# A change to a kernel

A Trainium2 kernel in Tile for eight cores. Each change is traced through the code before it is run; then its result is given, and at the end why.

## The inputs

From the reference program:

~~~python
kernel_name = 'mk_xattn_ffn_d1_seqx_r8_46d296'
~~~

The reference program's inputs, by name, type and shape, before any split over the cores:

~~~text
x: bfloat16 [4, 256, 128]
ctx_1024: bfloat16 [4, 1601, 128]
L0_xattn_Wq: bfloat16 [128, 128]
L0_xattn_bq: bfloat16 [128]
L0_xattn_Wk: bfloat16 [128, 128]
L0_xattn_bk: bfloat16 [128]
L0_xattn_Wv: bfloat16 [128, 128]
L0_xattn_bv: bfloat16 [128]
L0_ffn_router_weight: bfloat16 [8, 128]
L0_ffn_router_bias: bfloat16 [8]
L0_ffn_gate_up_proj: bfloat16 [8, 128, 512]
L0_ffn_gate_up_bias: bfloat16 [8, 512]
L0_ffn_down_proj: bfloat16 [8, 256, 128]
L0_ffn_down_bias: bfloat16 [8, 128]
~~~

## The kernel

This version passes the check below.

~~~python
import math
import concourse.bass as bass
from concourse import mybir
from concourse.masks import make_identity
from concourse.replica_groups import get_cc_xor_peer_info
BF = mybir.dt.bfloat16
F32 = mybir.dt.float32
ALU = mybir.AluOpType
ACT = mybir.ActivationFunctionType
AX = mybir.AxisListType
ET = mybir.EngineType
P = 128
NK = 1601
NB = 13
TAIL = NK - 12 * P
NA = 6
WA = NA * P
WB = NK - WA
E = 8
SCALE = 1.0 / (128.0 ** 0.5)
ALPHA = 1.702
LIMIT = 7.0
CAP = LIMIT / (1.0 + math.exp(-ALPHA * LIMIT))
def input_shard_spec():
    return {
        "x": (("core_a", "core_b"), "hbm", None),
        "ctx_1024": (("core_a", "core_b"), None, None),
    }
def perm(ap):
    return ap.rearrange("p (q t) -> p t q", t=2)
def kernel(tc, ins, outs):
    nc = tc.nc
    ins = {k: v.ap() if hasattr(v, "ap") and callable(v.ap) else v[:] for k, v in ins.items()}
    out = outs[0][:]
    out_v = out.rearrange("b (q t) d -> q b (t d)", t=2)
    with (
        tc.sbuf_pool(name="sb", bufs=1) as sb,
        tc.tile_pool(name="wk", bufs=2) as wk,
        tc.psum_pool(name="pa", bufs=1) as pa,
    ):
        every = sb.tile([P, 4, 2, P], BF, name="every")
        mine = sb.tile([P, P], BF, name="mine")
        engines = {ET.PE, ET.Activation, ET.DVE, ET.Pool, ET.SP}
        with tc.manual_schedule(engines=engines):
            t = loads(tc, nc, ins, sb, every)
        with tc.collective(
            replica_groups=[list(range(8))], shared_outs=[every[:]], sems=1
        ) as cc:
            (recv,) = cc.sems
            with tc.manual_schedule(engines=engines):
                body(tc, nc, t, sb, wk, pa, mine)
            for arm in tc.SwitchCoreId([ET.Pool], n=128):
                rank = arm.logical % 8
                base = arm.logical - rank
                if rank == 0:
                    inc = 2 * sum(
                        bin(get_cc_xor_peer_info(base + r, r).peer_dma_mask).count("1")
                        for r in range(1, 8)
                    )
                    cc.wait_entry_barrier(synchronizes=[every[:]])
                    for t in range(2):
                        nc.gpsimd.tensor_copy(
                            every[0:64, 0, t, :], mine[64 * t : 64 * t + 64, :]
                        )
                    cc.wait_inc(recv, inc, acquire=[every[:]])
                else:
                    info = get_cc_xor_peer_info(arm.logical, rank)
                    b, h = rank // 2, rank % 2
                    for t in range(2):
                        cc.remote_dma(
                            every[64 * h : 64 * h + 64, b, t, :],
                            mine[64 * t : 64 * t + 64, :],
                            remote_sem=recv,
                            pid=info.peer_pid,
                            routing_id=info.peer_routing_id,
                            dma_engine_mask=info.peer_dma_mask,
                        )
            nc.sync.dma_start(out=out_v, in_=every[:].rearrange("p b t d -> p b (t d)"))
class T:
    pass
def loads(tc, nc, ins, sb, every):
    t = T()
    def mk(name, shape, dt=BF):
        x = sb.tile(list(shape), dt, name=name)
        setattr(t, name, x)
        return x
    xt = mk("xt", (P, P))
    xp = mk("xp", (P, P))
    wq = mk("wq", (P, P))
    wkk = mk("wkk", (P, P))
    wv = mk("wv", (P, P))
    cx = [mk(f"cx{i}", (P, 4, P)) for i in range(3)]
    cxt = mk("cxt", (P, P))
    bk = mk("bk", (P, 1))
    bq = mk("bq", (P, 1))
    bvb = mk("bvb", (P, P))
    rw = mk("rw", (8, P))
    rbb = mk("rbb", (P, 8))
    gu = mk("gu", (P, E, 512))
    gub = mk("gub", (P, 256))
    dn = mk("dn", (P, E, 2, P))
    dnb = mk("dnb", (E, P))
    ident = mk("ident", (P, P))
    ctx = ins["ctx_1024"][0]
    cv = ctx[0 : 12 * P, :].rearrange("(p j) d -> p j d", j=12)
    xv = ins["x"][0].rearrange("(p t) d -> t p d", t=2)
    nc.gpsimd.dma_start(out=wkk[:], in_=ins["L0_xattn_Wk"])
    nc.sync.dma_start(out=xt[:], in_=ins["x"][0])
    nc.scalar.dma_start(out=wq[:], in_=ins["L0_xattn_Wq"])
    nc.scalar.preload_act_table_set("natural_log_exp_and_others")
    for i in range(3):
        nc.sync.dma_start(out=cx[i][:], in_=cv[:, 4 * i : 4 * i + 4, :])
    nc.sync.dma_start(out=cxt[0:TAIL, :], in_=ctx[12 * P : NK, :])
    nc.sync.dma_start(out=wv[:], in_=ins["L0_xattn_Wv"])
    zero = mk("zero", (P, 512))
    nc.vector.memset(zero[:], 0.0)
    nc.vector.memset(ident[:], 0.0)
    nc.vector.memset(every[:], 0.0)
    nc.vector.memset(gub[:], 0.0)
    nc.vector.memset(gub[32:33, :], 1.0)
    epst = mk("epst", (P, 1), F32)
    nc.vector.memset(epst[:], 1e-5)
    vv = mk("vv", (P, NB, P + 1))
    nc.vector.memset(vv[:, :, P : P + 1], 1.0)
    ecst = mk("ecst", (P, E), F32)
    nc.vector.memset(ecst[:], 2.718281828459045)
    sel8 = mk("sel8", (P, 8), F32)
    nc.vector.memset(sel8[:], 3.0e38)
    nc.gpsimd.affine_select(
        out=ident[:],
        in_=ident[:],
        compare_op=ALU.not_equal,
        fill=1.0,
        base=0,
        pattern=[[-1, P]],
        channel_multiplier=1,
    )
    with nc.allow_non_contiguous_dma(reason="bias columns"):
        nc.gpsimd.dma_start(out=bq[:], in_=ins["L0_xattn_bq"].rearrange("(p o) -> p o", o=1))
        nc.gpsimd.dma_start(out=bk[:], in_=ins["L0_xattn_bk"].rearrange("(p o) -> p o", o=1))
    nc.gpsimd.dma_start(
        out=bvb[:],
        in_=ins["L0_xattn_bv"].rearrange("(o d) -> o d", o=1).to_broadcast([P, P]),
    )
    nc.gpsimd.dma_start(
        out=rbb[:],
        in_=ins["L0_ffn_router_bias"].rearrange("(o d) -> o d", o=1).to_broadcast([P, 8]),
    )
    nc.sync.dma_start(out=xp[0:64, :], in_=xv[0])
    nc.sync.dma_start(out=xp[64:128, :], in_=xv[1])
    nc.sync.dma_start(out=rw[:], in_=ins["L0_ffn_router_weight"])
    nc.sync.dma_start(
        out=gub[0:16, :], in_=ins["L0_ffn_gate_up_bias"].rearrange("e (s n) -> (e s) n", n=256)
    )
    nc.sync.dma_start(out=dnb[:], in_=ins["L0_ffn_down_bias"])
    nc.sync.dma_start(out=gu[:], in_=ins["L0_ffn_gate_up_proj"].rearrange("e h n -> h e n"))
    nc.sync.dma_start(
        out=dn[:],
        in_=ins["L0_ffn_down_proj"].rearrange("e (i c) h -> i e c h", c=2),
    )
    mk("pid", (P, P))
    mk("sel", (P, 16))
    return t
def ln_stats(nc, wk, epst, xin, between=lambda: None):
    st = wk.tile([P, 6], F32, name="st")
    mv = wk.tile([P, 2], F32, name="mv")
    rs = wk.tile([P, 1], F32, name="rs")
    nc.vector.bn_stats(out=st[:], in_=xin)
    nc.vector.bn_aggr(out=mv[:], in_=st[:])
    nc.scalar.activation(rs[:], mv[:, 1:2], ACT.Ln, bias=epst)
    between()
    nc.scalar.activation(rs[:], rs[:], ACT.Exp, scale=-0.5)
    return mv, rs
def body(tc, nc, t, sb, wk, pa, mine):
    z, el, rl, rwT = attention(tc, nc, t, sb, wk, pa)
    experts(tc, nc, t, sb, wk, pa, mine, z, el, rl, rwT)
def bank(pool, name, dt=F32, shape=(P, 512), tag="a", bufs=3):
    return pool.tile(list(shape), dt, name=name, tag=tag, bufs=bufs)
def attention(tc, nc, t, sb, wk, pa):
    ident = t.ident
    vv, cx, zero = t.vv, (t.cx0, t.cx1, t.cx2), t.zero
    def col(name):
        return sb.tile([P, 1], F32, name=name)
    def warm(dst, n, w=P):
        for _ in range(n):
            nc.tensor.matmul(dst[:, 0:w], lhsT=zero[:, 0:P], rhs=zero[:, 0:w], start=True, stop=True)
    rwT = sb.tile([P, 8], BF, name="rwT")
    with tc.psum_pool(name="ps", bufs=1) as ps:
        dmy = ps.tile([P, 1024], F32, name="dmy", tag="s", bufs=2)
        warm(dmy, 5, 512)
        wq_ps = bank(pa, "wq_ps", BF)
        wk_ps = bank(pa, "wk_ps", BF)
        nc.tensor.transpose(wq_ps[:, 0:P], t.wq[:], ident[:])
        nc.tensor.transpose(wk_ps[:, 0:P], t.wkk[:], ident[:])
        wqT = sb.tile([P, P], BF, name="wqT")
        wkT = sb.tile([P, P], BF, name="wkT")
        mv1, rs1 = ln_stats(
            nc, wk, t.epst[:], t.xt[:], lambda: nc.scalar.copy(wqT[:], wq_ps[:, 0:P])
        )
        nc.scalar.copy(wkT[:], wk_ps[:, 0:P])
        xn = sb.tile([P, P], BF, name="xn")
        nc.vector.tensor_scalar(xn[:], t.xt[:], mv1[:, 0:1], rs1[:], ALU.subtract, ALU.mult)
        warm(dmy, 3)
        m_ps = bank(pa, "m_ps")
        nc.tensor.matmul(m_ps[:, 0:P], lhsT=wqT[:], rhs=wkT[:], start=True, stop=True)
        mg = sb.tile([P, P], BF, name="mg")
        nc.scalar.mul(mg[:], m_ps[:, 0:P], SCALE)
        xn_ps = bank(pa, "xn_ps", BF)
        nc.tensor.transpose(xn_ps[:, 0:P], xn[:], ident[:])
        pid = t.pid
        nc.vector.tensor_copy(pid[:].rearrange("p (t q) -> p t q", t=2), perm(ident[:]))
        xnT = sb.tile([P, P], BF, name="xnT")
        nc.vector.tensor_copy(xnT[:], xn_ps[:, 0:P])
        nc.tensor.matmul(dmy[:, 512:513], lhsT=wkT[:], rhs=t.bq[:], start=True, stop=True)
        b2 = col("b2")
        nc.scalar.mul(b2[:], dmy[:, 512:513], SCALE)
        cxT = sb.tile([P, NK], BF, name="cxT")
        t_ps = {}
        def ctx_T(i):
            tt = bank(pa, f"t_ps{i}", BF, (P, 1024))
            t_ps[i] = tt
            for j in range(4):
                nc.tensor.transpose(tt[:, j * P : (j + 1) * P], cx[i][:, j, :], ident[:])
            if i == 2:
                nc.tensor.transpose(
                    tt[:, 512 : 512 + TAIL], t.cxt[0:TAIL, :], ident[0:TAIL, 0:TAIL]
                )
        def ctx_E(eng, i):
            w = 512 if i < 2 else 512 + TAIL
            eng(cxT[:, 512 * i : 512 * i + w], t_ps[i][:, 0:w])
        ctx_T(0)
        ctx_E(nc.scalar.copy, 0)
        q_ps = bank(pa, "q_ps", tag="o", bufs=1)
        nc.tensor.matmul(q_ps[:, 0:P], lhsT=mg[:], rhs=xnT[:], start=True, stop=True)
        qT = sb.tile([P, P], BF, name="qT")
        nc.vector.tensor_scalar(qT[:], q_ps[:, 0:P], b2[:], None, ALU.add)
        ctx_T(1)
        ctx_E(nc.vector.tensor_copy, 1)
        nc.tensor.matmul(dmy[:, 513:514], lhsT=wqT[:], rhs=t.bk[:], start=True, stop=True)
        g = sb.tile([P, 1], BF, name="g")
        nc.scalar.mul(g[:], dmy[:, 513:514], SCALE)
        bqs = sb.tile([P, 1], BF, name="bqs")
        nc.scalar.mul(bqs[:], t.bq[:], SCALE)
        s_a = ps.tile([P, 1024], F32, name="s_a", tag="s", bufs=2)
        s_b = ps.tile([P, 1024], F32, name="s_b", tag="s", bufs=2)
        def score(tt, o, lo, hi):
            nc.tensor.matmul(
                tt[:, o : o + hi - lo], lhsT=qT[:], rhs=cxT[:, lo:hi], start=True, stop=True
            )
        def v_block(i):
            v_ps = bank(pa, f"v_ps{i}", F32, (P, 4, P))
            m = 4 if i < 3 else 1
            n = P if i < 3 else TAIL
            for j in range(m):
                k = 4 * i + j
                nc.tensor.matmul(
                    v_ps[0:n, j, :],
                    lhsT=cxT[:, k * P : k * P + n],
                    rhs=t.wv[:],
                    start=True,
                    stop=True,
                )
            return lambda: nc.scalar.copy(vv[0:n, 4 * i : 4 * i + m, 0:P], v_ps[0:n, 0:m, :])
        score(s_a, 0, 0, 512)
        ctx_T(2)
        ctx_E(nc.vector.tensor_copy, 2)
        score(s_a, 512, 512, WA)
        nc.tensor.matmul(q_ps[:, 256:257], lhsT=xnT[:], rhs=g[:], start=True, stop=False)
        nc.tensor.matmul(
            q_ps[:, 256:257], lhsT=bqs[:].to_broadcast([P, P]), rhs=t.bk[:], start=False, stop=True
        )
        v_block(0)()
        score(s_b, 0, WA, WA + 512)
        score(s_b, 512, WA + 512, NK)
        cp, cm = col("cp"), col("cm")
        nc.vector.tensor_scalar(cp[:], q_ps[:, 256:257], 100.0, None, ALU.add)
        nc.vector.tensor_scalar(cm[:], q_ps[:, 256:257], -100.0, None, ALU.add)
        v_block(1)()
        nmA, negA = col("nmA"), col("negA")
        nc.vector.tensor_reduce(out=nmA[:], in_=s_a[:, 0:WA], axis=AX.X, op=ALU.max, negate=True)
        nc.vector.tensor_scalar(negA[:], nmA[:], cp[:], cm[:], ALU.min, ALU.max)
        rw_ps = bank(pa, "rw_ps", BF)
        nc.tensor.transpose(rw_ps[:, 0:8], t.rw[:], ident[0:8, 0:8])
        v_ev2 = v_block(2)
        v_ev3 = v_block(3)
        xb = sb.tile([P, P], F32, name="xb")
        nc.gpsimd.tensor_tensor(out=xb[:], in0=t.xp[:], in1=t.bvb[:], op=ALU.add)
        pr = sb.tile([P, NK], BF, name="pr")
        lowA, low, fA = col("lowA"), col("low"), col("fA")
        nc.scalar.copy(rwT[:], rw_ps[:, 0:8])
        nc.scalar.activation(pr[:, 0:512], s_a[:, 0:512], ACT.Exp, bias=negA[:])
        nc.scalar.activation(lowA[:], cp[:], ACT.Exp, bias=negA[:], scale=-1.0)
        nc.scalar.activation(pr[:, 512:WA], s_a[:, 512:WA], ACT.Exp, bias=negA[:])
        v_ev2()
        nmB, nmx, negm = col("nmB"), col("nmx"), col("negm")
        nc.vector.tensor_reduce(out=nmB[:], in_=s_b[:, 0:WB], axis=AX.X, op=ALU.max, negate=True)
        nc.vector.tensor_tensor(nmx[:], nmA[:], nmB[:], ALU.min)
        nc.vector.tensor_scalar(negm[:], nmx[:], cp[:], cm[:], ALU.min, ALU.max)
        pT = sb.tile([P, NB, P], BF, name="pT")
        p_ps = {}
        def clampP(lo, hi, lw):
            nc.vector.tensor_scalar(pr[:, lo:hi], pr[:, lo:hi], 1.0, lw[:], ALU.min, ALU.max)
        def p_T(a, b, idt):
            tt = bank(pa, f"p_ps{a}", BF, (P, 4, P))
            p_ps[a] = tt
            for j in range(a, b):
                n = P if j < 12 else TAIL
                nc.tensor.transpose(tt[0:n, j - a, :], pr[:, j * P : j * P + n], idt[:])
        def p_E(eng, a, b):
            n = TAIL if a == 12 else P
            eng(pT[0:n, a:b, :], p_ps[a][0:n, 0 : b - a, :])
        o_ps = bank(pa, "o_ps", tag="o", bufs=1)
        def o_mm(a, b, off, start):
            for j in range(a, b):
                n = P if j < 12 else TAIL
                nc.tensor.matmul(
                    o_ps[:, off : off + P + 1],
                    lhsT=pT[0:n, j, :],
                    rhs=vv[0:n, j, :],
                    start=(start and j == a),
                    stop=(j == NA - 1 or j == NB - 1),
                )
        clampP(0, 512, lowA)
        p_T(0, 4, ident)
        clampP(512, WA, lowA)
        p_T(4, 6, ident)
        nc.scalar.activation(pr[:, WA : WA + 512], s_b[:, 0:512], ACT.Exp, bias=negm[:])
        nc.scalar.activation(fA[:], negA[:], ACT.Exp, bias=negm[:], scale=-1.0)
        nc.gpsimd.tensor_tensor(out=low[:], in0=lowA[:], in1=fA[:], op=ALU.mult)
        p_E(nc.vector.tensor_copy, 0, 4)
        o_mm(0, 4, 0, True)
        nc.scalar.activation(pr[:, WA + 512 : NK], s_b[:, 512:WB], ACT.Exp, bias=negm[:])
        p_E(nc.scalar.copy, 4, 6)
        v_ev3()
        o_mm(4, 6, 0, False)
        clampP(WA, WA + 512, low)
        p_T(6, 10, pid)
        clampP(WA + 512, NK, low)
        dfA = sb.tile([P, P], BF, name="dfA")
        nc.vector.tensor_scalar(dfA[:], pid[:], fA[:], None, ALU.mult)
        p_T(12, 13, pid)
        p_T(10, 12, pid)
        oa = sb.tile([P, P + 1], BF, name="oa")
        nc.scalar.copy(oa[:], o_ps[:, 0 : P + 1])
        p_E(nc.scalar.copy, 12, 13)
        p_E(nc.vector.tensor_copy, 6, 10)
        p_E(nc.scalar.copy, 10, 12)
        nc.tensor.matmul(
            o_ps[:, 256 : 256 + P + 1], lhsT=dfA[:], rhs=oa[:], start=True, stop=False
        )
        o_mm(6, 10, 256, False)
        for j in (12, 10, 11):
            n = P if j < 12 else TAIL
            nc.tensor.matmul(
                o_ps[:, 256 : 256 + P + 1],
                lhsT=pT[0:n, j, :],
                rhs=vv[0:n, j, :],
                start=False,
                stop=(j == 11),
            )
        z = sb.tile([P, P], F32, name="z")
        el = col("el")
        l_ps = o_ps[:, 256 + P : 257 + P]
        nc.vector.scalar_tensor_tensor(
            z[:], xb[:], l_ps, o_ps[:, 256 : 256 + P], ALU.mult, ALU.add
        )
        rl = col("rl")
        nc.vector.tensor_scalar(el[:], l_ps, l_ps, 1e-5, ALU.mult, ALU.mult)
        nc.vector.reciprocal(rl[:], l_ps)
    return z, el, rl, rwT
def experts(tc, nc, t, sb, wk, pa, mine, z, el, rl, rwT):
    ident, gu, gub, dn, dnb, sel = t.ident, t.gu, t.gub, t.dn, t.dnb, t.sel
    nc.gpsimd.tensor_copy(sel[:], ident[:, 0:16])
    nc.gpsimd.memset(sel[32:33, :].rearrange("p (e s) -> p e s", s=2)[:, :, 1:2], 1.0)
    mv2, rs2 = ln_stats(nc, wk, el[:], z[:])
    x2 = sb.tile([P, P], F32, name="x2")
    nc.gpsimd.tensor_tensor(out=x2[:], in0=z[:], in1=rl[:].to_broadcast([P, P]), op=ALU.mult)
    nc.scalar.preload_act_table_set("silu_and_others")
    hn = sb.tile([P, P], BF, name="hn")
    nc.vector.tensor_scalar(hn[:], z[:], mv2[:, 0:1], rs2[:], ALU.subtract, ALU.mult)
    with tc.psum_pool(name="pm", bufs=1, reuse_waits="tile") as pm:
        G, U = {}, {}
        def gu_bias(g):
            G[g] = pm.tile([P, 2, 2, P], F32, name="G", tag="G", bufs=2)
            U[g] = pm.tile([P, 2, 2, P], F32, name="U", tag="U", bufs=2)
            for half, gt in ((0, G[g]), (1, U[g])):
                for c in range(2):
                    nc.tensor.matmul(
                        gt[:, :, c, :],
                        lhsT=gub[:].rearrange("p (i c) -> p c i", c=2)[:, c, :],
                        rhs=sel[:]
                        .rearrange("p (e s) -> p s e", s=2)[:, half, 2 * g : 2 * g + 2]
                        .unsqueeze(2)
                        .to_broadcast([P, 2, P]),
                        start=(c == 0),
                        stop=False,
                        skip_group_check=True,
                    )
        def gu_mm(g, half):
            gt = (G, U)[half][g]
            for k in range(2):
                w = gu[:, 2 * g + k, 256 * half : 256 * half + 256].rearrange(
                    "p (i c) -> p c i", c=2
                )
                for c in range(2):
                    nc.tensor.matmul(
                        gt[:, k, c, :],
                        lhsT=w[:, c, :],
                        rhs=hT[:],
                        start=False,
                        stop=(k == 1 and c == 1),
                        skip_group_check=True,
                    )
        acc_ps = bank(pa, "acc_ps", tag="o", bufs=1)
        hT_ps = bank(pa, "hT_ps", BF)
        gu_bias(0)
        gu_bias(1)
        nc.tensor.transpose(hT_ps[:, 0:P], hn[:], ident[:])
        hT = sb.tile([P, P], BF, name="hT")
        nc.vector.tensor_copy(hT[:], hT_ps[:, 0:P])
        lg_ps = bank(pa, "lg_ps")
        gu_mm(0, 0)
        nc.tensor.matmul(lg_ps[:, 0:8], lhsT=hT[:], rhs=rwT[:], start=True, stop=True)
        gu_mm(0, 1)
        gu_mm(1, 0)
        gu_mm(1, 1)
        wr = sb.tile([P, 8], F32, name="wr")
        wrb = sb.tile([P, 8], BF, name="wrb")
        lg = sb.tile([P, 8], F32, name="lg")
        top = sb.tile([P, 8], F32, name="top")
        mk = sb.tile([P, 8], F32, name="mk")
        zz = sb.tile([P, 8], F32, name="zz")
        ez = sb.tile([P, 8], F32, name="ez")
        ezm = sb.tile([P, 8], F32, name="ezm")
        se = sb.tile([P, 1], F32, name="se")
        rse = sb.tile([P, 1], F32, name="rse")
        def router_a():
            nc.vector.tensor_tensor(lg[:], lg_ps[:, 0:8], t.rbb[:], ALU.add)
            nc.vector.max(top[:], lg[:])
            nc.gpsimd.tensor_tensor(
                out=zz[:], in0=lg[:], in1=top[:, 0:1].to_broadcast([P, 8]), op=ALU.subtract
            )
            nc.gpsimd.tensor_tensor(out=ez[:], in0=t.ecst[:], in1=zz[:], op=ALU.pow)
        def router_m():
            nc.vector.tensor_copy(t.sel8[:, 0:2], top[:, 0:2])
            nc.vector.match_replace(mk[:], t.sel8[:], lg[:], 3.2e38)
        def router_b():
            nc.vector.tensor_reduce(out=se[:], in_=ez[:], axis=AX.X, op=ALU.add)
            nc.vector.scalar_tensor_tensor(ezm[:], mk[:], 3.1e38, ez[:], ALU.is_ge, ALU.mult)
            nc.vector.reciprocal(rse[:], se[:])
            nc.vector.tensor_scalar(wr[:], ezm[:], rse[:], None, ALU.mult)
            nc.gpsimd.tensor_copy(wrb[:], wr[:])
        sg, up, y = {}, {}, {}
        def silu(g):
            sg[g] = wk.tile([P, 2, 2, P], BF, name="sg", bufs=4)
            nc.scalar.activation(sg[g][:], G[g][:], ACT.Silu, scale=ALPHA)
        def upcopy(g):
            up[g] = wk.tile([P, 2, 2, P], BF, name="up", bufs=4)
            nc.scalar.copy(up[g][:], U[g][:])
        def upclip(g):
            src = up.get(g)
            if src is None:
                up[g] = wk.tile([P, 2, 2, P], BF, name="up", bufs=4)
                src = U[g]
            nc.vector.tensor_scalar(up[g][:], src[:], LIMIT + 1, 1 - LIMIT, ALU.min, ALU.max)
        def glu(g):
            nc.vector.tensor_scalar(sg[g][:], sg[g][:], ALPHA * CAP, 1.0 / ALPHA, ALU.min, ALU.mult)
        def act(g, eng=nc.vector):
            eng.tensor_tensor(out=up[g][:], in0=up[g][:], in1=sg[g][:], op=ALU.mult)
        def down(g, dst=None):
            if dst is None:
                y[g] = bank(pa, f"y{g}", F32, (P, 4, P))
            for k in range(2):
                for c in range(2):
                    nc.tensor.matmul(
                        y[g][:, k, :] if dst is None else dst,
                        lhsT=up[g][:, k, c, :],
                        rhs=dn[:, 2 * g + k, c, :],
                        start=(c == 0 and dst is None),
                        stop=(c == 1 and (dst is None or k == 1)),
                        skip_group_check=dst is not None,
                    )
        yw = sb.tile([P, 6, P], BF, name="yw")
        def scale_y(e):
            nc.scalar.mul(yw[:, e, :], y[e // 2][:, e % 2, :], wr[:, e : e + 1])
        def add_y(e):
            nc.tensor.matmul(
                acc_ps[:, 0:P],
                lhsT=ident[:],
                rhs=yw[:, e, :],
                start=False,
                stop=False,
                skip_group_check=True,
            )
        wb = sb.tile([P, 2, P], BF, name="wb")
        wT = sb.tile([8, P], BF, name="wT")
        def spread():
            w_ps = bank(pa, "w_ps", F32, (P, 4, P))
            for k in range(2):
                nc.tensor.matmul(
                    w_ps[:, k, :],
                    lhsT=wrb[:, 6 + k : 7 + k].to_broadcast([P, P]),
                    rhs=ident[:],
                    start=True,
                    stop=True,
                )
            nc.tensor.matmul(w_ps[0:8, 2, :], lhsT=wrb[:], rhs=ident[:], start=True, stop=True)
            nc.scalar.copy(wb[:], w_ps[:, 0:2, :])
            nc.scalar.copy(wT[:], w_ps[0:8, 2, :])
            nc.tensor.matmul(
                acc_ps[:, 0:P],
                lhsT=wT[:],
                rhs=dnb[:],
                start=True,
                stop=False,
                skip_group_check=True,
            )
        silu(0)
        router_a()
        upclip(0)
        silu(1)
        upcopy(1)
        glu(0)
        act(0)
        gu_bias(2)
        gu_mm(2, 0)
        gu_mm(2, 1)
        router_m()
        silu(2)
        glu(1)
        upclip(1)
        act(1)
        down(0)
        gu_bias(3)
        gu_mm(3, 0)
        gu_mm(3, 1)
        silu(3)
        router_b()
        upcopy(3)
        down(1)
        upclip(2)
        spread()
        glu(2)
        act(2)
        glu(3)
        for e in range(4):
            scale_y(e)
        nc.vector.tensor_tensor(
            sg[3][:],
            sg[3][:],
            wb[:].unsqueeze(2).to_broadcast([P, 2, 2, P]),
            ALU.mult,
        )
        down(2)
        upclip(3)
        for e in range(4):
            add_y(e)
        act(3)
        for e in range(4, 6):
            scale_y(e)
        for e in range(4, 6):
            add_y(e)
        down(3, acc_ps[:, 0:P])
        nc.vector.tensor_tensor(mine[:], acc_ps[:, 0:P], x2[:], ALU.add)
~~~

## The check

Each version is built for the chip and then run in the instruction-level simulator with its race detector on. The run must end, and the outputs must be finite and agree with the reference within bounds. A version can fail by a data race, a semaphore race, a deadlock, NaN or inf, wrong values, a read of memory that it has not written, or a refusal by the build. The simulator fills memory that was never written with NaN and refuses most reads of bytes that still belong to an earlier tile. Tile gives a tile its slot at its first write; tiles of one tag take their slots in the order in which the code first writes them, while other ready work may be reordered; a deadlock over slots is found when the kernel is built. The race detector takes semaphore waits and drains, with what follows from them, as order. Queue order serves between TensorE's matmuls and transposes, except in the row-tile case below; on another engine it does not order a compute instruction's write after an earlier compute instruction's read, whatever the distance. It also counts as data races, when nothing orders them, two engines on one PSUM bank and 32-partition quadrant, reads included; two matmuls from different row tiles of one tiling mode into one bank and quadrant; and two Pool instructions in which different Q7 cores both read or both write the same 16 partitions, the cores being counted from each operand's start partition. A wait on an engine's compute instruction covers its earlier compute instructions. Most reads of SBUF or PSUM bytes last written under another tensor's name are refused, padding included.

## Change 1, to the kernel above

~~~diff
--- before.py
+++ after.py
@@ -115,15 +115,12 @@
     zero = mk("zero", (P, 512))
     nc.vector.memset(zero[:], 0.0)
     nc.vector.memset(ident[:], 0.0)
-    nc.vector.memset(every[:], 0.0)
     nc.vector.memset(gub[:], 0.0)
     nc.vector.memset(gub[32:33, :], 1.0)
     epst = mk("epst", (P, 1), F32)
     nc.vector.memset(epst[:], 1e-5)
     vv = mk("vv", (P, NB, P + 1))
     nc.vector.memset(vv[:, :, P : P + 1], 1.0)
-    ecst = mk("ecst", (P, E), F32)
-    nc.vector.memset(ecst[:], 2.718281828459045)
     sel8 = mk("sel8", (P, 8), F32)
     nc.vector.memset(sel8[:], 3.0e38)
     nc.gpsimd.affine_select(
@@ -146,6 +143,7 @@
         out=rbb[:],
         in_=ins["L0_ffn_router_bias"].rearrange("(o d) -> o d", o=1).to_broadcast([P, 8]),
     )
+    nc.gpsimd.memset(every[:], 0.0)
     nc.sync.dma_start(out=xp[0:64, :], in_=xv[0])
     nc.sync.dma_start(out=xp[64:128, :], in_=xv[1])
     nc.sync.dma_start(out=rw[:], in_=ins["L0_ffn_router_weight"])
@@ -161,19 +159,20 @@
     mk("pid", (P, P))
     mk("sel", (P, 16))
     return t
-def ln_stats(nc, wk, epst, xin, between=lambda: None):
+def ln_stats(nc, wk, epst, xin, between=lambda: None, after_stats=lambda: None):
     st = wk.tile([P, 6], F32, name="st")
     mv = wk.tile([P, 2], F32, name="mv")
     rs = wk.tile([P, 1], F32, name="rs")
     nc.vector.bn_stats(out=st[:], in_=xin)
+    after_stats()
     nc.vector.bn_aggr(out=mv[:], in_=st[:])
     nc.scalar.activation(rs[:], mv[:, 1:2], ACT.Ln, bias=epst)
     between()
     nc.scalar.activation(rs[:], rs[:], ACT.Exp, scale=-0.5)
     return mv, rs
 def body(tc, nc, t, sb, wk, pa, mine):
-    z, el, rl, rwT = attention(tc, nc, t, sb, wk, pa)
-    experts(tc, nc, t, sb, wk, pa, mine, z, el, rl, rwT)
+    z, el, rl, l_ps, rwT = attention(tc, nc, t, sb, wk, pa)
+    experts(tc, nc, t, sb, wk, pa, mine, z, el, rl, l_ps, rwT)
 def bank(pool, name, dt=F32, shape=(P, 512), tag="a", bufs=3):
     return pool.tile(list(shape), dt, name=name, tag=tag, bufs=bufs)
 def attention(tc, nc, t, sb, wk, pa):
@@ -186,6 +185,20 @@
             nc.tensor.matmul(dst[:, 0:w], lhsT=zero[:, 0:P], rhs=zero[:, 0:w], start=True, stop=True)
     rwT = sb.tile([P, 8], BF, name="rwT")
     with tc.psum_pool(name="ps", bufs=1) as ps:
+        cxT = sb.tile([P, NK], BF, name="cxT")
+        t_ps = {}
+        def ctx_T(i):
+            tt = bank(pa, f"t_ps{i}", BF, (P, 1024))
+            t_ps[i] = tt
+            for j in range(4):
+                nc.tensor.transpose(tt[:, j * P : (j + 1) * P], cx[i][:, j, :], ident[:])
+            if i == 2:
+                nc.tensor.transpose(
+                    tt[:, 512 : 512 + TAIL], t.cxt[0:TAIL, :], ident[0:TAIL, 0:TAIL]
+                )
+        def ctx_E(eng, i):
+            w = 512 if i < 2 else 512 + TAIL
+            eng(cxT[:, 512 * i : 512 * i + w], t_ps[i][:, 0:w])
         dmy = ps.tile([P, 1024], F32, name="dmy", tag="s", bufs=2)
         warm(dmy, 5, 512)
         wq_ps = bank(pa, "wq_ps", BF)
@@ -200,7 +213,8 @@
         nc.scalar.copy(wkT[:], wk_ps[:, 0:P])
         xn = sb.tile([P, P], BF, name="xn")
         nc.vector.tensor_scalar(xn[:], t.xt[:], mv1[:, 0:1], rs1[:], ALU.subtract, ALU.mult)
-        warm(dmy, 3)
+        warm(dmy, 2)
+        ctx_T(0)
         m_ps = bank(pa, "m_ps")
         nc.tensor.matmul(m_ps[:, 0:P], lhsT=wqT[:], rhs=wkT[:], start=True, stop=True)
         mg = sb.tile([P, P], BF, name="mg")
@@ -214,27 +228,12 @@
         nc.tensor.matmul(dmy[:, 512:513], lhsT=wkT[:], rhs=t.bq[:], start=True, stop=True)
         b2 = col("b2")
         nc.scalar.mul(b2[:], dmy[:, 512:513], SCALE)
-        cxT = sb.tile([P, NK], BF, name="cxT")
-        t_ps = {}
-        def ctx_T(i):
-            tt = bank(pa, f"t_ps{i}", BF, (P, 1024))
-            t_ps[i] = tt
-            for j in range(4):
-                nc.tensor.transpose(tt[:, j * P : (j + 1) * P], cx[i][:, j, :], ident[:])
-            if i == 2:
-                nc.tensor.transpose(
-                    tt[:, 512 : 512 + TAIL], t.cxt[0:TAIL, :], ident[0:TAIL, 0:TAIL]
-                )
-        def ctx_E(eng, i):
-            w = 512 if i < 2 else 512 + TAIL
-            eng(cxT[:, 512 * i : 512 * i + w], t_ps[i][:, 0:w])
-        ctx_T(0)
         ctx_E(nc.scalar.copy, 0)
+        ctx_T(1)
         q_ps = bank(pa, "q_ps", tag="o", bufs=1)
         nc.tensor.matmul(q_ps[:, 0:P], lhsT=mg[:], rhs=xnT[:], start=True, stop=True)
         qT = sb.tile([P, P], BF, name="qT")
         nc.vector.tensor_scalar(qT[:], q_ps[:, 0:P], b2[:], None, ALU.add)
-        ctx_T(1)
         ctx_E(nc.vector.tensor_copy, 1)
         nc.tensor.matmul(dmy[:, 513:514], lhsT=wqT[:], rhs=t.bk[:], start=True, stop=True)
         g = sb.tile([P, 1], BF, name="g")
@@ -287,11 +286,9 @@
         nc.gpsimd.tensor_tensor(out=xb[:], in0=t.xp[:], in1=t.bvb[:], op=ALU.add)
         pr = sb.tile([P, NK], BF, name="pr")
         lowA, low, fA = col("lowA"), col("low"), col("fA")
-        nc.scalar.copy(rwT[:], rw_ps[:, 0:8])
         nc.scalar.activation(pr[:, 0:512], s_a[:, 0:512], ACT.Exp, bias=negA[:])
         nc.scalar.activation(lowA[:], cp[:], ACT.Exp, bias=negA[:], scale=-1.0)
         nc.scalar.activation(pr[:, 512:WA], s_a[:, 512:WA], ACT.Exp, bias=negA[:])
-        v_ev2()
         nmB, nmx, negm = col("nmB"), col("nmx"), col("negm")
         nc.vector.tensor_reduce(out=nmB[:], in_=s_b[:, 0:WB], axis=AX.X, op=ALU.max, negate=True)
         nc.vector.tensor_tensor(nmx[:], nmA[:], nmB[:], ALU.min)
@@ -320,20 +317,28 @@
                     start=(start and j == a),
                     stop=(j == NA - 1 or j == NB - 1),
                 )
+        def fill(n, w=P):
+            warm(o_ps[:, 392:512], n, min(w, 120))
         clampP(0, 512, lowA)
+        fill(10)
         p_T(0, 4, ident)
         clampP(512, WA, lowA)
         p_T(4, 6, ident)
+        nc.scalar.activation(fA[:], negA[:], ACT.Exp, bias=negm[:], scale=-1.0)
         nc.scalar.activation(pr[:, WA : WA + 512], s_b[:, 0:512], ACT.Exp, bias=negm[:])
-        nc.scalar.activation(fA[:], negA[:], ACT.Exp, bias=negm[:], scale=-1.0)
         nc.gpsimd.tensor_tensor(out=low[:], in0=lowA[:], in1=fA[:], op=ALU.mult)
         p_E(nc.vector.tensor_copy, 0, 4)
+        fill(4)
         o_mm(0, 4, 0, True)
+        fill(4)
         nc.scalar.activation(pr[:, WA + 512 : NK], s_b[:, 512:WB], ACT.Exp, bias=negm[:])
         p_E(nc.scalar.copy, 4, 6)
+        v_ev2()
         v_ev3()
+        nc.scalar.copy(rwT[:], rw_ps[:, 0:8])
         o_mm(4, 6, 0, False)
         clampP(WA, WA + 512, low)
+        fill(2)
         p_T(6, 10, pid)
         clampP(WA + 512, NK, low)
         dfA = sb.tile([P, P], BF, name="dfA")
@@ -345,6 +350,7 @@
         p_E(nc.scalar.copy, 12, 13)
         p_E(nc.vector.tensor_copy, 6, 10)
         p_E(nc.scalar.copy, 10, 12)
+        fill(3)
         nc.tensor.matmul(
             o_ps[:, 256 : 256 + P + 1], lhsT=dfA[:], rhs=oa[:], start=True, stop=False
         )
@@ -366,13 +372,12 @@
         )
         rl = col("rl")
         nc.vector.tensor_scalar(el[:], l_ps, l_ps, 1e-5, ALU.mult, ALU.mult)
-        nc.vector.reciprocal(rl[:], l_ps)
-    return z, el, rl, rwT
-def experts(tc, nc, t, sb, wk, pa, mine, z, el, rl, rwT):
+    return z, el, rl, l_ps, rwT
+def experts(tc, nc, t, sb, wk, pa, mine, z, el, rl, l_ps, rwT):
     ident, gu, gub, dn, dnb, sel = t.ident, t.gu, t.gub, t.dn, t.dnb, t.sel
     nc.gpsimd.tensor_copy(sel[:], ident[:, 0:16])
     nc.gpsimd.memset(sel[32:33, :].rearrange("p (e s) -> p e s", s=2)[:, :, 1:2], 1.0)
-    mv2, rs2 = ln_stats(nc, wk, el[:], z[:])
+    mv2, rs2 = ln_stats(nc, wk, el[:], z[:], after_stats=lambda: nc.vector.reciprocal(rl[:], l_ps))
     x2 = sb.tile([P, P], F32, name="x2")
     nc.gpsimd.tensor_tensor(out=x2[:], in0=z[:], in1=rl[:].to_broadcast([P, P]), op=ALU.mult)
     nc.scalar.preload_act_table_set("silu_and_others")
@@ -415,12 +420,16 @@
         hT_ps = bank(pa, "hT_ps", BF)
         gu_bias(0)
         gu_bias(1)
+        for _ in range(8):
+            nc.tensor.matmul(
+                acc_ps[:, 384:512], lhsT=t.zero[:, 0:P], rhs=t.zero[:, 0:P], start=True, stop=True
+            )
         nc.tensor.transpose(hT_ps[:, 0:P], hn[:], ident[:])
         hT = sb.tile([P, P], BF, name="hT")
         nc.vector.tensor_copy(hT[:], hT_ps[:, 0:P])
         lg_ps = bank(pa, "lg_ps")
+        nc.tensor.matmul(lg_ps[:, 0:8], lhsT=hT[:], rhs=rwT[:], start=True, stop=True)
         gu_mm(0, 0)
-        nc.tensor.matmul(lg_ps[:, 0:8], lhsT=hT[:], rhs=rwT[:], start=True, stop=True)
         gu_mm(0, 1)
         gu_mm(1, 0)
         gu_mm(1, 1)
@@ -434,20 +443,29 @@
         ezm = sb.tile([P, 8], F32, name="ezm")
         se = sb.tile([P, 1], F32, name="se")
         rse = sb.tile([P, 1], F32, name="rse")
+        th = sb.tile([P, 8], F32, name="th")
+        om = sb.tile([P, 8], F32, name="om")
+        rom = sb.tile([P, 8], F32, name="rom")
         def router_a():
             nc.vector.tensor_tensor(lg[:], lg_ps[:, 0:8], t.rbb[:], ALU.add)
             nc.vector.max(top[:], lg[:])
-            nc.gpsimd.tensor_tensor(
-                out=zz[:], in0=lg[:], in1=top[:, 0:1].to_broadcast([P, 8]), op=ALU.subtract
-            )
-            nc.gpsimd.tensor_tensor(out=ez[:], in0=t.ecst[:], in1=zz[:], op=ALU.pow)
+            nc.vector.tensor_scalar(zz[:], lg[:], top[:, 0:1], None, ALU.subtract)
+            nc.vector.tensor_copy(t.sel8[:, 0:2], top[:, 0:2])
         def router_m():
-            nc.vector.tensor_copy(t.sel8[:, 0:2], top[:, 0:2])
             nc.vector.match_replace(mk[:], t.sel8[:], lg[:], 3.2e38)
-        def router_b():
+        def router_t():
+            nc.scalar.activation(th[:], zz[:], ACT.Tanh, scale=0.5)
+        def router_e():
+            nc.vector.tensor_scalar(om[:], th[:], -1.0, 1.0, ALU.mult, ALU.add)
+            router_m()
+            nc.vector.reciprocal(rom[:], om[:])
+        def router_f():
+            nc.vector.scalar_tensor_tensor(ez[:], th[:], 1.0, rom[:], ALU.add, ALU.mult)
+        def router_g():
             nc.vector.tensor_reduce(out=se[:], in_=ez[:], axis=AX.X, op=ALU.add)
             nc.vector.scalar_tensor_tensor(ezm[:], mk[:], 3.1e38, ez[:], ALU.is_ge, ALU.mult)
             nc.vector.reciprocal(rse[:], se[:])
+        def router_h():
             nc.vector.tensor_scalar(wr[:], ezm[:], rse[:], None, ALU.mult)
             nc.gpsimd.tensor_copy(wrb[:], wr[:])
         sg, up, y = {}, {}, {}
@@ -517,42 +535,47 @@
             )
         silu(0)
         router_a()
+        router_t()
         upclip(0)
         silu(1)
+        router_e()
         upcopy(1)
         glu(0)
+        router_f()
         act(0)
+        router_g()
         gu_bias(2)
         gu_mm(2, 0)
         gu_mm(2, 1)
-        router_m()
         silu(2)
         glu(1)
+        router_h()
         upclip(1)
         act(1)
         down(0)
         gu_bias(3)
         gu_mm(3, 0)
         gu_mm(3, 1)
+        scale_y(0)
+        scale_y(1)
         silu(3)
-        router_b()
         upcopy(3)
+        upclip(2)
+        glu(2)
+        spread()
         down(1)
-        upclip(2)
-        spread()
-        glu(2)
         act(2)
         glu(3)
-        for e in range(4):
-            scale_y(e)
+        scale_y(2)
+        scale_y(3)
+        upclip(3)
+        down(2)
         nc.vector.tensor_tensor(
             sg[3][:],
             sg[3][:],
             wb[:].unsqueeze(2).to_broadcast([P, 2, 2, P]),
             ALU.mult,
         )
-        down(2)
-        upclip(3)
         for e in range(4):
             add_y(e)
         act(3)
~~~

### Trace

1. The hunks in order:
   - `loads`: the zeroing of `every` moves from VectorE to a GpSimd memset after the bias DMAs; `ecst` is removed.
   - `ln_stats`: gains an `after_stats` hook. `body`, `attention` and `experts` pass `l_ps`.
   - `ctx_T`/`ctx_E` are defined earlier; `ctx_T(0)` moves before `m_ps`, and `ctx_T(1)` before `q_ps` (tag "a", 3 banks). `warm(dmy, 3)` becomes 2.
   - The ACT copies `rwT` and `v_ev2()` move from before the softmax transposes to after `p_E(nc.scalar.copy, 4, 6)`.
   - `fill(n)` is new: matmuls into `o_ps[:, 392:512]` with start and stop set, placed in five spots. The `fA` activation swaps with its neighbour.
   - `reciprocal(rl)` moves into `ln_stats`; 8 warm matmuls go to `acc_ps[:, 384:512]`; the `lg_ps` matmul moves before `gu_mm(0, 0)`.
   - Router: `pow` becomes Tanh plus VectorE arithmetic (`th`, `om`, `rom`), split into parts. The tail order of `scale_y`, `spread`, `down` and `upclip` changes.

2. `every` zeroing. It stays inside `loads`, before the collective. The entry barrier `cc.wait_entry_barrier(synchronizes=[every[:]])` and `shared_outs=[every[:]]` stand as before, and a GpSimd memset of SBUF is a legal operation. All 128 partitions and every column of `every` are covered by the same slice as before. The only reader of `ecst` was the removed `pow`, so no name dangles.

3. Tag "a" through the early part. First writes in order: wq, wk, t0, m, xn, t1, t2, v0, v1, rw, v2, v3. Three slots exist (`bufs=3`).
   - t0 takes the third slot.
   - m takes the slot freed by the `wqT` copy, which is already in the ACT stream inside `ln_stats`.
   - xn takes wk's slot, after the `wkT` copy.
   - t1 needs one of t0, m or xn. `mg`, `xnT` and `ctx_E(nc.scalar.copy, 0)` all stand above `ctx_T(1)`.
   - t2 comes after `ctx_E(nc.vector.tensor_copy, 1)`.
   - v0 and v1 are evacuated at once by `v_block(0)()` and `v_block(1)()`.
   No cycle appears here.

4. Tag "a" at the softmax. After `v_block(1)()` the code writes `rw_ps` (transpose of `t.rw`), then `v_ev2 = v_block(2)` and `v_ev3 = v_block(3)`. The two lambdas are deferred, so v2 and v3 stay live, and rw waits for its `rwT` copy. Three tiles hold three slots. The next first write of the tag is `p_T(0, 4, ident)`, which makes `p_ps0`. Which reader frees a slot for it?

5. Before the change, `nc.scalar.copy(rwT[:], rw_ps[:, 0:8])` and `v_ev2()` both stood ahead of `p_T(0, 4)` and waited only on finished PE work. So p0 had rw's slot, p4 had v2's, and p6 could take p0's. Only v3 was evacuated late.

6. After the change the ACT stream runs: exp into `pr[:, 0:512]`, `lowA`, exp into `pr[:, 512:WA]`, `fA`, exp WA, exp WA+512, `p_E(nc.scalar.copy, 4, 6)`, `v_ev2()`, `v_ev3()`, `rwT`. All three releases stand behind `p_E(..., 4, 6)`. That copy reads `p_ps[4]`, written by `p_T(4, 6)`. On PE, `p_T(4, 6)` stands behind `p_T(0, 4)` and itself needs a free slot.

7. The cycle is: `p_T(0, 4)` waits for the release of rw, v2 or v3; each release waits for ACT to pass `p_E(4, 6)`; `p_E(4, 6)` waits for `p_ps4`; `p_ps4` is first written after `p_ps0`. Could the scheduler hoist `v_ev2`? The body is traced inside `tc.manual_schedule(engines=engines)` with PE and Activation in the set. The name and the hand-placed evacuations indicate that code order is kept; its implementation is not printed. Every reuse followed in steps 3 and 5 is satisfiable in code order. The other PSUM pools offer no slot, since tag "a" has its own three banks. In code order the deadlock does not depend on timing, and the build would find it.

8. `fill` as a separate question: does it harm the accumulation in `o_ps`? `o_mm(0, 4, 0, True)` starts group A in columns 0..128 of the bank, and its stop comes only at j == 5. Then `fill(4)` issues matmuls with start=True over columns 392..511 of the same bank on all 128 output partitions. The Trainium skill's PSUM page states that a first matmul clears the written bits of the whole 2 KiB bank across the quadrants it writes. So at j = 4, with start=False, columns 0..128 have clear bits and are overwritten. The sums for j = 0..3 (512 of the 768 keys in A) are lost. `oa` would hold only j = 4 and 5, and `z` would be wrong.

9. The other fills. `fill(10)` precedes group A, and its own start does no harm. `fill(2)` follows `o_mm(4, 6)`, when A is complete; bits are cleared but data stays, and `oa` reads data. `fill(3)` precedes the start=True of the `dfA` matmul. In the experts, the 8 matmuls on `acc_ps[:, 384:512]` precede `spread()`, whose matmul has start=True. Columns 392..511 do not overlap 256..384.

10. `l_ps` is read by `reciprocal` in `experts`, before `acc_ps` (tag "o", one slot) is first written by the 8 matmuls. That reader is traced earlier, so the release includes it, and `rl` is written before `x2` reads it. No stale read.

11. Router arithmetic: with z = zz, (1 + tanh(z/2)) / (1 − tanh(z/2)) = e^z. For zz ≤ 0, `om` is at least 1, so no division by zero. `sel8[:, 0:2]` is copied in `router_a`, before `match_replace`. `th`, `om` and `rom` are each written before use. Tanh reads SBUF.

12. Tail slots for tag "a": hT, lg, y0, y1, w, y2. Now `spread()` comes before `down(1)`: hT, lg and y0 are followed by w (hT freed by its copy) and y1 (lg freed in `router_a`). y2 needs y0, w or y1; `scale_y(0)`, `scale_y(1)` and the `wb`, `wT` copies precede `down(2)`. `scale_y(0)` needs `wr` from `router_h`, already traced. `dnb` and `wrb` are ready for `spread`. No cycle here.

13. Ranking. The slot cycle of steps 4 to 7 would be met at build, before any value exists. The cleared bits of step 8 would matter only if the scheduler did hoist an evacuation. The forecast is a deadlock over the three slots of tag "a", with step 8's fault as the runner-up.

Verdict before the run: it deadlocks (chance of passing: 2 in 100).

### Result

The version deadlocked.

~~~text
concourse.bass_interp.DeadlockException: Deadlock detected!
Tile p_ps0_304 (needed by I-305, InstMatmult from kernel.py::305) is waiting for a slot of tag 'a' of pool 'pa' (bufs=3); all of that tag's slots are held by rw_ps_267, v_ps2_269, v_ps3_274.
If the tiles on a line above must be live at the same time, raise bufs= for their tag or give some of them another tag.
Core 0, ins I-306, InstMatmult from kernel.py::305 deadlocked waiting for instruction I-305, InstMatmult from kernel.py::305 to start in instruction I-306
Core 0, ins I-307, InstMatmult from kernel.py::305 deadlocked waiting for instruction I-305, InstMatmult from kernel.py::305 to start in instruction I-307
Core 0, ins I-312, InstMatmult from kernel.py::305 deadlocked waiting for instruction I-305, InstMatmult from kernels/tile_own_b
~~~

## Trying a fix

Steps 4 to 7 found it: `p_ps0_304` waits at I-305 while `rw_ps_267`, `v_ps2_269` and `v_ps3_274` hold all three banks. Two early releases must serve `p_ps0` and `p_ps4`. Step 8's mid-group `fill(4)` is mended too. The message's last line is cut.

~~~diff
--- before.py
+++ after.py
@@ -287,7 +287,9 @@
         pr = sb.tile([P, NK], BF, name="pr")
         lowA, low, fA = col("lowA"), col("low"), col("fA")
+        nc.scalar.copy(rwT[:], rw_ps[:, 0:8])
         nc.scalar.activation(pr[:, 0:512], s_a[:, 0:512], ACT.Exp, bias=negA[:])
         nc.scalar.activation(lowA[:], cp[:], ACT.Exp, bias=negA[:], scale=-1.0)
         nc.scalar.activation(pr[:, 512:WA], s_a[:, 512:WA], ACT.Exp, bias=negA[:])
+        v_ev2()
         nmB, nmx, negm = col("nmB"), col("nmx"), col("negm")
         nc.vector.tensor_reduce(out=nmB[:], in_=s_b[:, 0:WB], axis=AX.X, op=ALU.max, negate=True)
@@ -331,13 +333,10 @@
         fill(4)
         o_mm(0, 4, 0, True)
-        fill(4)
         nc.scalar.activation(pr[:, WA + 512 : NK], s_b[:, 512:WB], ACT.Exp, bias=negm[:])
         p_E(nc.scalar.copy, 4, 6)
-        v_ev2()
         v_ev3()
-        nc.scalar.copy(rwT[:], rw_ps[:, 0:8])
         o_mm(4, 6, 0, False)
         clampP(WA, WA + 512, low)
-        fill(2)
+        fill(6)
         p_T(6, 10, pid)
         clampP(WA + 512, NK, low)
~~~

The `rwT` copy and `v_ev2()` free two banks before `p_T(0, 4)` and `p_T(4, 6)`; `p_E(0, 4)`, `p_E(4, 6)` and `v_ev3()` free three for the later transposes. The four fill matmuls now follow the stop at j = 5, where clearing bits leaves the data, so `oa` holds all six blocks. The tail needs no fourth bank. What remains is mainly the Tanh router and the Pool memset of `every`. Chance of passing: 86 in 100.

The patched version passed the check.

The run confirms that the slots suffice and that the edits pass together; it was not run on a chip. The deadlock is cured. The late `rwT` copy and `v_ev2()` are given up, and four fills move. "Two early releases must serve" both tiles is unproven: `p_E(nc.vector.tensor_copy, 0, 4)` reads nothing of `p_ps4`, so one might do. Evacuating `v_ps3` early is another place. No run tested the fill edits alone.

## Why change 1 failed

The deciding rule has two parts: by the check's text, tiles of one tag are first written in code order, and a tile's slot is released only after its last use. A release that depends on a later tile of that tag therefore cannot serve an earlier one. Before the change, two evacuations ahead of the first softmax transpose, each waiting only on finished TensorE work, protected these lines.

On a chip. The build stops while the instructions are being ordered, so no program exists and nothing reaches a chip.

The trace in hindsight. Steps 4 to 6 decided the case and hold in what they say of the holders and their releases. Step 7 rested partly on a guess, that `manual_schedule` keeps code order, since its implementation is not printed; the result shows that no evacuation was hoisted to free a slot.

Step 8's second fault was never met by a run, because the failing version stopped at build and the patched version no longer has a fill inside group A. The Trainium skill's PSUM page supports the reading: a matmul with `start=True` there clears the written bits of the bank, and 4 × 128 = 512 of A's 768 keys would be lost. The patched version keeps the tail order of step 12 and the router of step 11, and it passed.

To carry over. When a change delays the copies that evacuate PSUM tiles, count the tag's live tiles at each later first write and check that at least one releasing copy does not stand behind an instruction that needs that new tile or one after it. When filler matmuls with `start=True` are added, check that no accumulation group is open in their bank and quadrants.
